# A change to a kernel

A Trainium2 kernel in raw Bass. Each change is traced through the code before it is run; then its result is given, and at the end why.

## The inputs

The reference program's inputs, by name, type and shape:

~~~text
x: float32 [8, 256, 128]
ctx_512: float32 [8, 64, 64]
g_xattn: float32 [1]
g_ffn: float32 [1]
L0_xattn_Wk: float32 [128, 128]
L0_xattn_bk: float32 [128]
L0_xattn_Wq: float32 [128, 128]
L0_xattn_bq: float32 [128]
L0_xattn_Wv: float32 [128, 128]
L0_xattn_bv: float32 [128]
L0_xattn_Wck: float32 [64, 128]
L0_xattn_bck: float32 [128]
L0_xattn_Wcq: float32 [128, 128]
L0_xattn_bcq: float32 [128]
L0_xattn_Wcv: float32 [64, 128]
L0_xattn_bcv: float32 [128]
L0_xattn_Wp: float32 [128, 128]
L0_xattn_bp: float32 [128]
L0_ffn_Wr: float32 [128, 8]
L0_ffn_br: float32 [8]
L0_ffn_ln_g: float32 [128]
L0_ffn_ln_b: float32 [128]
L0_ffn_W1: float32 [8, 128, 512]
L0_ffn_b1: float32 [8, 512]
L0_ffn_W2: float32 [8, 512, 128]
L0_ffn_b2: float32 [8, 128]
~~~

## The kernel

This version passes the check below. Parts that the changes do not touch are left out, as marked.

~~~python
from contextlib import ExitStack
import concourse.bass as bass
from concourse import mybir
ALU = mybir.AluOpType
ACT = mybir.ActivationFunctionType
AX_X = mybir.AxisListType.X
F32 = mybir.dt.float32
BF16 = mybir.dt.bfloat16
I32 = mybir.dt.int32
U32 = mybir.dt.uint32
P = 128
B = 8
T = 256
TC = 64
C = 128
H = 16
D = C // H
NP = H // 2
NT = B * T // P
# ... lines 20 to 25 left out
R = 2 * D
NS = 2
SHIFT = 3 * R
QROWS, KROWS = 4 * R, 3 * R
# ... lines 30 to 33 left out
RING = 3
VW = 48
NBLK = NT + E - 1
STRIDE = B * T + P
# ... lines 38 to 40 left out
def build(nc, a, out):
    nchunk = 4
    CT = 4
    with ExitStack() as ctx:
        def sb(name, shape, dt=F32):
            return ctx.enter_context(nc.sbuf_tensor(name, shape, dt))
        def sem(name):
            return ctx.enter_context(nc.semaphore(name))
        def buf(b):
            return int(isinstance(b, int) and b == B - 2)
        def dram(name, shape, dt):
            return nc.dram_tensor(name, shape, dt, kind="Internal").ap()
        ps_all = ctx.enter_context(nc.psum_tensor("ps_all", [P, 8 * 512], F32))
        def pb(i, n=1):
            return ps_all[:, 512 * i:512 * (i + n)]
        q_scr = dram("q_scr", [B, 2, QROWS, NP * T], BF16)
        k_scr = dram("k_scr", [B, KROWS, NP * T], BF16)
        kc_scr = dram("kc_scr", [KROWS, NP * B * TC], BF16)
        m_scr = dram("m_scr", [2 * B, NS, 32, P], BF16)
        xs_scr = dram("xs_scr", [NSLOT, XW], F32)
        x_sb = sb("x_sb", [P, NT, C])
# ... lines 62 to 69 stand in the diff
        Vz = sb("Vz", [P, 2, 2, H // 2, VW])
        Vcz = sb("Vcz", [P, 2, NP // 2, 32])
        ident = sb("ident", [P, P])
        ident_bf = sb("ident_bf", [P, P], BF16)
        causal = sb("causal", [P, P], BF16)
        before = sb("before", [P, P], BF16)
        ones_bf = sb("ones_bf", [P, P], BF16)
        half_neg = sb("half_neg", [P, 2 * NT])
        eps2 = sb("eps2", [P, 2])
        wpack = sb("wpack", [P, 5 * C + E])
        w_q = wpack[:, 0:3 * C].rearrange("p (j c) -> p j c", j=3)
        w_v = wpack[:, 3 * C:4 * C]
        w_p = wpack[:, 4 * C:5 * C]
# ... lines 83 to 89 left out
        own_rows = cols[:, 8:10]
        one_rows = cols[:, 10:12]
# ... lines 92 to 97 left out
        att_bias = sb("att_bias", [P, C])
        tanh_g = sb("tanh_g", [P, 2])
        ctx_sb = sb("ctx_sb", [P, 4, TC])
        ctxT = sb("ctxT", [TC, B * TC])
        ctxT2 = sb("ctxT2", [TC, B, 2, TC])
        st6 = sb("st6", [P, NT, 6])
        mv = sb("mv", [P, NT, 2])
        rstd = sb("rstd", [P, NT])
        xh = sb("xh", [P, 2, CT, C])
        xT = sb("xT", [P, 2, CT * P])
        flat = probs[:].rearrange("p n q -> p (n q)")
        w12 = sb("w12", [P, E * F + E * FC * C])
        full = w12[:, 0:1536].rearrange("p (j t) -> p j t", j=3)
# ... lines 111 to 121 stand in the diff
        o_sb = sb("o_sb", [P, 512])
        rec = sb("rec", [P, 32])
        yn = sb("yn", [P, 2, 2, 64])
        y_sb = sb("y_sb", [P, 2, C])
        yT = sb("yT", [P, T])
        xb = sb("xb", [P, 2, C])
        w1 = w12[:, 0:E * F].rearrange("p (e f) -> p e f", e=E)
        w2 = w12[:, E * F:].rearrange("p (e k c) -> p e k c", e=E, k=FC)
        b1_bc = kflat[:, 0:E * F].rearrange("p (e f) -> p e f", e=E)
        b2_bc = kflat[:, E * F:E * F + E * C].rearrange("p (e c) -> p e c", e=E)
        zrow = sb("zrow", [P, XW])
        iota_i = sb("iota_i", [P, 32], I32)
        iota = sb("iota", [P, 32])
# ... lines 135 to 138 left out
        zT = sb("zT", [P, T])
# ... lines 140 to 155 left out
        slot = sb("slot", [P, 2, 2], I32)
# ... lines 157 to 168 left out
        def part(width, n):
            found = [flat[:, at[0] + width * i:at[0] + width * i + width] for i in range(n)]
# ... lines 171 to 178 left out
        s_stand_sp = sem("sp_wait_stands_alone")
# ... lines 180 to 184 left out
        s_zero = sem("operands_zeroed")
# ... lines 186 to 200 left out
        s_st = sem("stats_step")
        s_rstd = sem("rstd_done")
        s_xh = sem("xhat_done")
        s_xTp = sem("xhat_transposed")
        s_xT = sem("xT_copied")
        s_pr = sem("projections_done")
        s_full = sem("projections_copied")
        s_v = sem("values_copied")
        s_pw = [sem(f"pieces_written_{c}") for c in range(4)]
        s_p1 = sem("first_piece_done")
        s_p2 = sem("rest_done")
        s_p2b = sem("second_piece_done")
        s_p3 = sem("third_piece_done")
# ... lines 214 to 220 stand in the diff
        s_mt = sem("maxima_transposed")
        s_n1 = sem("shift1_done")
        s_n2 = sem("shift2_done")
        s_mw = sem("shift_written")
        s_mr = sem("shift_rows_loaded")
        s_stt = sem("scoresT_ready")
        s_exp = sem("exp_done")
        s_sel = sem("probs_masked")
        s_vz = sem("v_blocks_ready")
        s_vcz = sem("vc_blocks_ready")
        s_pv = sem("pv_done")
        s_osb = sem("o_copied")
        s_ot = sem("o_transposed")
# ... lines 234 to 272 left out
        def score_banks(hf, j):
            if isinstance(hf, int) and hf < 3:
# ... lines 275 to 283 left out
        NLD = 3
        def dead_slots(eng, experts):
            eng.wait_ge(s_slot, 1)
            for e in experts:
                row = eng.value_load(fill_i[0:1, e:e + 1], min_val=0, max_val=E * STRIDE)
                eng.dma_start(xs_scr[bass.ds(row, P)], zrow[:]).then_inc(s_dead, 16)
        @block.sync
        def _(sp):
# ... lines 292 to 297 left out
            sp.wait_ge(s_zero, 1)
            for ty in range(2):
                sp.dma_start(q_scr[:, ty, SHIFT:QROWS, :].rearrange("b r t -> r b t"),
                             zrows[0:R].unsqueeze(1).to_broadcast([R, B, NP * T])).then_inc(s_init, 16)
            def write_context_keys():
                sp.wait_ge(s_kcp, 4)
                sp.dma_start(kc_scr.rearrange("(i r) (n t) -> (r n) i t", i=3, n=NP), cpiece).then_inc(s_kcw, 16)
            def load_context_keys():
                sp.wait_ge(s_kcw, 16)
                for run in KRUNS:
                    sp.dma_start(Kc0[run[0]:run[0] + run[2]], kc_scr[run[1]:run[1] + run[2]]).then_inc(s_kcl, 16)
            def write_pieces(c):
                for j in range(3):
                    sp.wait_ge(s_p3, 3 * c + j + 1)
                    for bb in range(2):
                        b = 2 * c + bb
                        dst = k_scr[b] if j == 1 else q_scr[b, j // 2, 0:SHIFT]
                        sp.dma_start(dst.rearrange("(i r) (n t) -> (r n) i t", i=3, n=NP),
                                     piece[c % 2][:, j, :, bb * T:(bb + 1) * T]).then_inc(s_pw[c], 16)
            def load(b):
# ... lines 318 to 332 stand in the diff
                                 .rearrange("o y r t -> r (o y) t")).then_inc(s_ldq, 16)
            def shifts(hf, b, half):
                sp.wait_ge(s_n2, hf + 1)
                sp.sem_inc(s_stand_sp, 1)
                sp.dma_start(m_scr[bass.ds(hf, 1)].rearrange("o i r q -> r (o i) q"), shift[:]).then_inc(s_mw, 16)
                sp.wait_ge(s_mw, 16 * (hf + 1))
                sp.sem_inc(s_stand_sp, 1)
                sp.dma_start(QQ[SHIFT:SHIFT + 2 * NS, bass.ds(b % RING, 1), :, 4 * half:4 * half + 4, :]
                             .rearrange("i o y n t -> i (o y) (n t)"),
                             m_scr[bass.ds(hf, 1)].rearrange("o i (h y r) q -> (o i h) y (r q)", h=2, y=2)
# ... lines 343 to 358 stand in the diff
            load(2)
            shifts(0, 0, 0)
            write_pieces(3)
            shifts(1, 0, 1)
            sp.wait_ge(s_pw[3], 16 * 6)
            sp.wait_ge(s_io, 4)
            sp.dma_start(xs_scr[E * STRIDE:NSLOT], zrow[:]).then_inc(s_xsz, 16)
            def body(b, ld, m0, m1):
                if ld:
                    sp.wait_ge(s_stt, 8 * b)
                    sp.sem_inc(s_stand_sp, 1)
                    load(b + 2)
# ... lines 371 to 381 left out
            sp.wait_ge(s_stt, 8 * B)
            sp.dma_start(kflat[:, 0:E * (F + C)], a["bpack"].partition_broadcast(P)).then_inc(s_eb, 16)
            dead_slots(sp, range(E // 2))
            def load_block(j, v):
                if not isinstance(j, int) or j >= U:
                    sp.wait_ge(s_yc, 2 * (j - U) + 2)
                    sp.sem_inc(s_stand_sp, 1)
                row = sp.value_load(row_i[0:1, bass.ds(j, 1)], min_val=0, max_val=E * STRIDE)
                sp.dma_start(rx[v], xs_scr[bass.ds(row, P)]).then_inc(s_rx[v], 16)
# ... lines 391 to 403 left out
        def _(pool):
            pool.memset(ident[:], 0.0).then_inc(s_cst, 1)
            pool.memset(causal[:], 0.0).then_inc(s_cst, 1)
            pool.memset(before[:], 1.0).then_inc(s_cst, 1)
            pool.memset(half_neg[:], -0.5).then_inc(s_cst, 1)
            pool.memset(ones_bf[:], 1.0).then_inc(s_cst, 1)
            pool.memset(eps2[:], EPS).then_inc(s_cst, 1)
            pool.wait_ge(s_cst, 6)
            pool.affine_select(out=ident[:], in_=ident[:], compare_op=ALU.not_equal, fill=1.0, base=0,
                               pattern=[[-1, P]], channel_multiplier=1).then_inc(s_cst, 1)
            pool.affine_select(out=causal[:], in_=causal[:], compare_op=ALU.is_ge, fill=NEG, base=0,
                               pattern=[[-1, P]], channel_multiplier=1).then_inc(s_cst, 1)
            pool.affine_select(out=before[:], in_=before[:], compare_op=ALU.is_gt, fill=0.0, base=0,
                               pattern=[[1, P]], channel_multiplier=-1).then_inc(s_cst, 1)
            pool.wait_ge(s_cst, 9)
# ... lines 419 to 424 stand in the diff
                pool.tensor_tensor(rstd[:, sl], rstd[:, sl], half_neg[:, 0:CT], ALU.pow).then_inc(s_rstd, 1)
# ... lines 426 to 438 stand in the diff
                    if j == 0 and c >= 2:
                        pool.wait_ge(s_pw[c - 2], 16 * 6)
                    pool.tensor_tensor(piece[c % 2][:, j, last, :], rest[:, j, :], piece[c % 2][:, j, 1, :],
                                       ALU.subtract).then_inc(s_p3, 1)
                if c == 0:
                    pool.memset(M[:], 0.0).then_inc(s_zero, 1)
                    pool.memset(Vz[:], 0.0).then_inc(s_zero, 1)
                    pool.memset(Vcz[:], 0.0).then_inc(s_zero, 1)
                    pool.wait_ge(s_zero, 7)
                    pool.memset(Vz[:, :, :, :, 24:25], 1.0).then_inc(s_zero, 1)
                    pool.memset(Vcz[0:64, :, :, 8:9], 1.0).then_inc(s_zero, 1)
                    pool.wait_ge(s_zero, 9)
                    pool.memset(Vcz[64:128, :, :, 24:25], 1.0).then_inc(s_zero, 1)
# ... lines 452 to 457 stand in the diff
                    pool.memset(zrow[:], 0.0).then_inc(s_io, 1)
                    pool.wait_ge(s_io, 3)
                    pool.memset(zrow[:, XW - 1:XW].bitcast(I32), DEAD).then_inc(s_io, 1)
                    pool.iota(region_i[:], pattern=[[STRIDE, E]], base=0, channel_multiplier=0).then_inc(s_io, 1)
                    pool.tensor_copy(iota[:], iota_i[:]).then_inc(s_io, 1)
            def v_blocks(hf, b, half):
                if not isinstance(hf, int) or hf >= 2:
                    pool.wait_ge(s_pv, hf - 1)
                    pool.sem_inc(s_stand_pool, 1)
                pool.tensor_copy(Vz[:, half, :, :, 16:24],
                                 v_all[:, bass.ds(2 * b, 2), 64 * half:64 * half + 64]
                                 .rearrange("p k (h d) -> p k h d", d=D)).then_inc(s_vz, 1)
            def select(b, k):
                pool.wait_ge(s_exp, 8 * b + k + 1)
                pool.sem_inc(s_stand_pool, 1)
# ... lines 473 to 475 left out
            def y_sum(hf, half):
                pool.wait_ge(s_yn, hf + 1)
                if half == 0 and (not isinstance(hf, int) or hf >= 2):
                    pool.wait_ge(s_yt, bass_half(hf))
                pool.tensor_tensor(y_sb[:, :, 64 * half:64 * half + 64], yn[:, 0], yn[:, 1], ALU.add).then_inc(s_y, 1)
            def bass_half(hf):
                return hf // 2
            def ffn_norm(b):
# ... lines 484 to 487 left out
                if not isinstance(b, int) or b >= 1:
                    pool.wait_ge(s_xn, 2 * b)
                pool.tensor_tensor(rs[:, 1, :], mvz[:, :, 1], rs[:, 0, :], ALU.mult).then_inc(s_zr, 1)
                pool.wait_ge(s_zr, n0 + 2)
                pool.tensor_tensor(rs[:, 1, :], rs[:, 1, :], rs[:, 0, :], ALU.mult).then_inc(s_zr, 1)
                pool.wait_ge(s_zr, n0 + 3)
                pool.tensor_tensor(rs[:, 1, :], rs[:, 1, :], eps2[:], ALU.add).then_inc(s_zr, 1)
                pool.wait_ge(s_zr, n0 + 4)
                pool.tensor_tensor(rs[:, 1, :], rs[:, 1, :], half_neg[:, 0:2], ALU.pow).then_inc(s_zr, 1)
            def record(b):
                pool.wait_ge(s_xn, 2 * b + 2)
                pool.sem_inc(s_stand_pool, 1)
                pool.tensor_copy(rcd[:, buf(b), :, C:2 * C], x_sb[:, bass.ds(2 * b, 2), :]).then_inc(s_xc, 1)
            def scatter(b):
                pool.wait_ge(s_xc, b + 1)
                pool.sem_inc(s_stand_pool, 1)
                pool.wait_ge(s_rt, NRT * b + NRT)
                pool.sem_inc(s_stand_pool, 1)
                for t in range(2):
                    pool.indirect_dma_start(out=xs_scr, out_offset=bass.IndirectOffsetOnAxis(
                        ap=slot[:, buf(b), t:t + 1].bitcast(U32), axis=0), in_=rcd[:, buf(b), t, :], in_offset=None
                        ).then_inc(s_sc[buf(b)], 16)
            def body(b, prev3, prev2, prev, cur):
                for k in range(NP):
# ... lines 512 to 525 left out
                    if prev:
                        if k == 3:
                            y_sum(2 * b - 1, 1)
                        if k == 4:
                            if not isinstance(b, int) or b >= 2:
                                pool.wait_ge(s_x1, b - 1)
                            pool.sem_inc(s_stand_pool, 1)
                            pool.tensor_tensor(
                                xb[:], x_sb[:, bass.ds(2 * b - 2, 2), :],
                                att_bias[:].unsqueeze(1).to_broadcast([P, 2, C]), ALU.add).then_inc(s_xb, 1)
            pool.wait_ge(s_zero, 10)
# ... lines 537 to 547 left out
            def write_out(j, v):
                pool.wait_ge(s_yc, 2 * j + 2)
                pool.sem_inc(s_stand_pool, 1)
                pool.indirect_dma_start(out=out, out_offset=bass.IndirectOffsetOnAxis(
                    ap=yg[v][:, C:C + 1].bitcast(U32), axis=0), in_=yg[v][:, 0:C], in_offset=None,
                    bounds_check=B * T - 1, oob_is_err=False).then_inc(s_yw[v], 16)
# ... lines 554 to 561 left out
        def _(act):
# ... lines 563 to 575 left out
            for c in range(nchunk):
# ... lines 577 to 592 left out
                if c == 0:
                    act.wait_ge(s_kcps, 1)
                    act.activation(cfull, pb(6), ACT.Identity, bias=b_col[:, 3:4]).then_inc(s_kcf, 1)
            def exp(b, k):
                act.wait_ge(s_stt, 8 * b + k + 1)
                if not isinstance(b, int) or b >= 1:
                    act.wait_ge(s_pv, 2 * b - 1 + k // 4)
                act.activation(probs[:, k, :], pb(2 + 2 * (k % 2), 2), ACT.Exp).then_inc(s_exp, 1)
            def vc_blocks(hf, b, half):
                if not isinstance(hf, int) or hf >= 2:
                    act.wait_ge(s_pv, hf - 1)
                for hh in range(2):
                    pr = slice(64 * hh, 64 * hh + 64)
                    act.copy(
                        Vcz[pr, half, :, 16 * hh:16 * hh + 8],
                        vc_all[pr, bass.ds(b, 1), 64 * half:64 * half + 64]
                        .rearrange("p o (n s d) -> p (o n) s d", s=2, d=D)[:, :, hh, :]).then_inc(s_vcz, 1)
            def shift1(hf):
                act.wait_ge(s_mt, hf + 1)
                if not isinstance(hf, int) or hf >= 1:
                    act.wait_ge(s_mw, 16 * hf)
                act.activation(shift[:, 0, :], pb(7)[0:32, 0:P], ACT.Copy, scale=-1.0).then_inc(s_n1, 1)
            def o_copy(hf):
                act.wait_ge(s_pv, hf + 1)
                if not isinstance(hf, int) or hf >= 1:
                    act.wait_ge(s_ot, hf)
                act.copy(o_sb[:], pb(6)).then_inc(s_osb, 1)
            def yT_copy(b):
                act.wait_ge(s_yt, b + 1)
                act.copy(yT[:], pb(7)[:, 0:T]).then_inc(s_yts, 1)
            def zT_copy(b):
                act.wait_ge(s_zTp, b + 1)
                act.copy(zT[:], pb(7)[:, 0:T]).then_inc(s_zT, 1)
            def body(b, prev2, prev, cur, m):
                for k in range(NP):
# ... lines 628 to 649 left out
            def xn_norm(b):
                act.wait_ge(s_zr, 5 * b + 5)
                if isinstance(b, int) and b == B - 1:
                    act.wait_ge(s_sc[0], 32 * (b - 1))
                elif not isinstance(b, int) or 1 <= b < B - 2:
# ... lines 655 to 661 left out
            act.wait_ge(s_zero, 10)
# ... lines 663 to 674 left out
            def block_T(j, v):
                act.wait_ge(s_gT, j + 1)
                if not isinstance(j, int) or j >= 2:
                    act.wait_ge(s_h, j - 1)
                act.activation(xnT[v], pb(6 + v)[:, 0:P], ACT.Identity, bias=ln_b, scale=ln_g).then_inc(s_gTc, 1)
            def hidden_T(j, v):
                act.wait_ge(s_hT, j + 1)
                if not isinstance(j, int) or j >= 2:
                    act.wait_ge(s_yp, j - 1)
                act.activation(hidT[v], pb(2 + v), ACT.Relu).then_inc(s_hTc, 1)
            def step(j, n, first, last):
                if not last:
                    block_T(j + 1, (n + 1) % 2)
                if not first:
                    hidden_T(j - 1, (n + 1) % 2)
            block_T(0, 0)
            for n in range(U):
                step(n, n, n == 0, False)
            with act.Fori(1, NBLK // U) as i:
                for n in range(U):
                    step(U * i + n, n, False, False)
            for j in range(NBLK - NBLK % U, NBLK):
                step(j, j % U, False, j == NBLK - 1)
# ... lines 698 to 711 stand in the diff
                for t in range(CT * c, CT * c + CT):
                    ins = dve.bn_stats(st6[:, t, :], x_sb[:, t, :])
                ins.then_inc(s_st, 1)
                dve.wait_ge(s_st, 3 * c + 1)
                for t in range(CT * c, CT * c + CT):
                    ins = dve.bn_aggr(mv[:, t, :], st6[:, t, :])
                ins.then_inc(s_st, 1)
                dve.wait_ge(s_st, 3 * c + 2)
                dve.tensor_scalar(rstd[:, sl], mv[:, sl, 1], EPS, None, ALU.add).then_inc(s_st, 1)
            def xhat(c):
                dve.wait_ge(s_rstd, c + 1)
                if c >= 2:
                    dve.wait_ge(s_xTp, c - 1)
                for i in range(CT):
                    t = CT * c + i
                    ins = dve.tensor_scalar(xh[:, c % 2, i, :], x_sb[:, t, :], mv[:, t, 0:1], rstd[:, t:t + 1],
                                            ALU.subtract, ALU.mult)
# ... lines 729 to 744 left out
            dve.tensor_scalar(b_col[:, 0:1], b_col[:, 0:1], SCALE, None, ALU.mult).then_inc(s_wp, 1)
            dve.tensor_scalar(b_col[:, 2:3], b_col[:, 2:3], SCALE, None, ALU.mult).then_inc(s_wp, 1)
# ... lines 747 to 750 left out
            dve.tensor_tensor(bvs[:], bv_col[:, 0:1], bv_col[:, 1:2], ALU.add).then_inc(s_bvs, 1)
            dve.tensor_scalar(w_p, w_p, tanh_g[:, 0:1], None, ALU.mult).then_inc(s_wp, 1)
            dve.tensor_scalar(bp_bc, bp_bc, tanh_g[:, 0:1], None, ALU.mult).then_inc(s_wp, 1)
            dve.wait_ge(s_bvs, 1)
            dve.tensor_copy(bvs_w[:], bvs[:, 0:1].to_broadcast([P, P])).then_inc(s_bvs, 1)
            stats(2)
            stats(3)
            for c in range(nchunk):
# ... lines 759 to 762 left out
                if c == 0:
                    dve.wait_ge(s_vcps, 1)
                    dve.tensor_copy(vc_all[:, 0:4, :], pb(7).rearrange("p (b c) -> p b c", b=4)).then_inc(s_vc, 1)
                    dve.wait_ge(s_kcf, 1)
                    dve.tensor_copy(cpiece[:, 2, :], cfull).then_inc(s_kcp, 1)
                    dve.wait_ge(s_kcp, 1)
                    dve.tensor_tensor(cfull, cfull, cpiece[:, 2, :], ALU.subtract).then_inc(s_kcp, 1)
                    dve.wait_ge(s_kcp, 2)
                    dve.tensor_copy(cpiece[:, 1, :], cfull).then_inc(s_kcp, 1)
                    dve.wait_ge(s_kcp, 3)
                    dve.tensor_tensor(cpiece[:, 0, :], cfull, cpiece[:, 1, :], ALU.subtract).then_inc(s_kcp, 1)
                if c == 1:
                    dve.wait_ge(s_vcps, 2)
                    dve.tensor_copy(vc_all[:, 4:8, :], pb(6).rearrange("p (b c) -> p b c", b=4)).then_inc(s_vc, 1)
# ... lines 777 to 783 stand in the diff
                                          own_rows[:, h:h + 1], one_rows[:, h:h + 1], ALU.mult,
                                          ALU.add).then_inc(s_kcpad, 1)
            def reduce(hf, j):
                g = 4 * hf + j
                at = score_banks(hf, j)[0]
                for i in range(2):
                    dve.wait_ge(s_s, 2 * g + i + 1)
                    dve.tensor_reduce(top[:, j, 8 * i:8 * i + 8], pb(at[i]).rearrange("p (g k) -> p g k", k=64), AX_X,
                                      ALU.max).then_inc(s_red, 1)
            def maxima(hf):
                Mv = M[:, 0:32].rearrange("p (h y n u) -> p y h n u", y=2, h=2, n=4)
                dve.wait_ge(s_red, 8 * hf + 8)
                if not isinstance(hf, int) or hf >= 1:
# ... lines 797 to 805 left out
            def shift2(hf):
                dve.wait_ge(s_n1, hf + 1)
                dve.scalar_tensor_tensor(out=shift[:, 1, :], in0=pb(7)[0:32, 0:P], scalar=-1.0,
                                         in1=shift[:, 0, :], op0=ALU.mult, op1=ALU.subtract).then_inc(s_n2, 1)
            def normalise(hf):
# ... lines 811 to 814 left out
                if not isinstance(hf, int) or hf >= 1:
                    dve.wait_ge(s_y, hf)
                dve.tensor_tensor(yn[:].rearrange("p y u (g d) -> p (y u g) d", d=D), O[:, :, 0:8],
                                  rec[:].unsqueeze(2).to_broadcast([P, 32, D]), ALU.mult).then_inc(s_yn, 1)
            def x1(b):
                dve.wait_ge(s_att, b + 1)
                dve.wait_ge(s_xb, b + 1)
                dve.tensor_tensor(x_sb[:, bass.ds(2 * b, 2), :], pb(7)[:, 0:2 * C]
                                  .rearrange("p (u c) -> p u c", u=2), xb[:], ALU.add).then_inc(s_x1, 1)
            def ffn_stats(b):
                at = 3 * b
                dve.wait_ge(s_x1, b + 1)
                for i in range(2):
                    ins = dve.bn_stats(st6z[:, i, :], x_sb[:, bass.ds(2 * b + i, 1), :].rearrange("p o c -> p (o c)"))
                ins.then_inc(s_zst, 1)
                dve.wait_ge(s_zst, at + 1)
                dve.sem_inc(s_stand_dve, 1)
# ... lines 832 to 835 left out
                dve.tensor_scalar(rs[:, 0, :], mvz[:, :, 1], EPS, None, ALU.add).then_inc(s_zst, 1)
            def z_norm(b):
                dve.wait_ge(s_zr, 5 * b + 1)
                if not isinstance(b, int) or b >= 1:
                    dve.wait_ge(s_xn, 2 * b)
                for i in range(2):
                    dve.tensor_scalar(z[:, i, :], x_sb[:, bass.ds(2 * b + i, 1), :].rearrange("p o c -> p (o c)"),
                                      mvz[:, i, 0:1], rs[:, 0, i:i + 1], ALU.subtract, ALU.mult).then_inc(s_z, 1)
            def logits(b):
                dve.wait_ge(s_lgp, b + 1)
                dve.tensor_tensor(logit[:],
                                  pb(7)[:, 0:2 * E].rearrange("p (t e) -> p t e", t=2),
                                  br_bc.unsqueeze(1).to_broadcast([P, 2, E]), ALU.add).then_inc(s_lg, 1)
            two = lambda v: v.unsqueeze(1).to_broadcast([P, 2, E])
            each = lambda v: v.unsqueeze(2).to_broadcast([P, 2, E])
            def choose(b, n):
# ... lines 852 to 861 left out
                if n == 4:
                    dve.wait_ge(s_rt, at + 3)
                    dve.tensor_tensor(ties[:], ties[:], two(desc[:]), ALU.mult).then_inc(s_rt, 1)
# ... lines 865 to 870 left out
            def place(b, n):
                at = NRT * b
                if n == 7:
                    dve.wait_ge(s_ge, b + 1)
                    dve.tensor_reduce(gate[:], work[:], AX_X, ALU.add).then_inc(s_rt, 1)
# ... lines 876 to 878 left out
                if n == 9:
                    dve.wait_ge(s_rt, at + 8)
                    if isinstance(b, int) and b != B - 2:
                        dve.wait_ge(s_xn, 2 * b + 2)
                    dve.tensor_scalar(rcd[:, buf(b), :, 2 * C], gate[:], tanh_g[:, 1:2], None, ALU.mult).then_inc(s_rt, 1)
                if n == 10:
                    dve.wait_ge(s_rkp, b + 1)
                    dve.tensor_tensor(pos[:], pb(7)[:, P:P + 2 * E].rearrange("p (t e) -> p t e", t=2), two(fill[:]),
                                      ALU.add).then_inc(s_rt, 1)
                if n == 11:
                    dve.wait_ge(s_rt, at + 10)
                    dve.tensor_tensor(fill[:], fill[:], pb(7)[:, P + 2 * E:P + 3 * E], ALU.add).then_inc(s_rt, 1)
                if n == 12:
                    dve.wait_ge(s_rt, at + 10)
                    dve.tensor_tensor(pos[:], pos[:], onehot[:], ALU.mult).then_inc(s_rt, 1)
                if n == 13:
                    dve.wait_ge(s_rt, at + 12)
                    dve.tensor_reduce(slot_f[:], pos[:], AX_X, ALU.add).then_inc(s_rt, 1)
                if n == 14:
                    dve.tensor_copy(rcd[:, buf(b), :, 2 * C + 1].bitcast(I32), tok[:]).then_inc(s_rt, 1)
                if n == 15:
                    dve.wait_ge(s_rt, at + 14)
                    dve.tensor_scalar(tok[:], tok[:], float(T), None, ALU.add).then_inc(s_rt, 1)
                if n == 16:
                    dve.wait_ge(s_rt, at + 13)
                    dve.tensor_copy(slot[:, buf(b)], slot_f[:]).then_inc(s_rt, 1)
            def body(b, prev3, prev2, prev, p1a, p1b):
                for k in range(NP):
                    if prev3:
                        for n in ((7,), (8,), (12,), (13, 14), (15, 16))[k] if k < 5 else ():
                            place(b - 3, n)
                    if (p1a and k < 4) or (p1b and k >= 4):
                        reduce(2 * b + 3 + k // 4, k % 4)
                    if prev and k == 0:
                        normalise(2 * b - 2)
                    if prev2 and k == 0:
                        ffn_stats(b - 2)
                    if prev2 and k == 1:
# ... lines 917 to 924 stand in the diff
                        logits(b - 2)
                    if p1a and k == 5:
                        shift2(2 * b + 3)
                    if prev and k == 7:
                        x1(b - 1)
                    if (p1a and k == 3) or (p1b and k == 7):
                        maxima(2 * b + 3 + k // 4)
                    if prev3 and k == 1:
                        for n in (9, 10, 11):
                            place(b - 3, n)
                    if prev2:
                        for n in ((1,), (2, 3), (4,), (5, 6))[k - 4] if k >= 4 else ():
                            choose(b - 2, n)
            for hf in range(3):
                for j in range(4):
                    reduce(hf, j)
# ... lines 941 to 948 stand in the diff
            dve.tensor_copy(tok[:], tok_i[:]).then_inc(s_pre, 1)
            dve.tensor_copy(region[:], region_i[:]).then_inc(s_pre, 1)
            dve.tensor_copy(fill[:], region_i[:]).then_inc(s_pre, 1)
            dve.tensor_scalar(iota_p[:], iota[:], float(P), None, ALU.mult).then_inc(s_pre, 1)
            dve.wait_ge(s_pre, 5)
            body(0, False, False, False, True, True)
            body(1, False, False, True, True, True)
            body(2, False, True, True, True, True)
            with dve.Fori(3, 6) as b:
                body(b, True, True, True, True, True)
            body(6, True, True, True, True, False)
            body(7, True, True, True, False, False)
# ... lines 961 to 970 left out
            did(dve.tensor_tensor(over[:], count[:].unsqueeze(2).to_broadcast([P, E, NT]),
                                  iota_p[:, 0:NT].unsqueeze(1).to_broadcast([P, E, NT]), ALU.is_gt))
            did(dve.tensor_reduce(nblk[:], over[:], AX_X, ALU.add))
            a_, b_ = nblk, nb[0]
            for sh in (1, 2, 4):
                dve.tensor_copy(b_[:, 0:sh], a_[:, 0:sh]).then_inc(s_rt, 1)
                step[0] += 1
                did(dve.tensor_tensor(b_[:, sh:E], a_[:, sh:E], a_[:, 0:E - sh], ALU.add))
                a_, b_ = b_, nb[1] if b_ is nb[0] else nb[0]
            did(dve.tensor_tensor(passed[:], iota[:, 0:NBLK].unsqueeze(2).to_broadcast([P, NBLK, E]),
                                  a_[:].unsqueeze(1).to_broadcast([P, NBLK, E]), ALU.is_ge))
            did(dve.tensor_reduce(own_f[:], passed[:], AX_X, ALU.add))
            did(dve.tensor_scalar(own_f[:], own_f[:], float(E - 1), None, ALU.min))
            did(dve.tensor_copy(owner[:], own_f[:]))
            did(dve.tensor_scalar(jump[:], nblk[:], -float(P), float(STRIDE), ALU.mult, ALU.add))
            did(dve.tensor_tensor(passed[:], passed[:], jump[:].unsqueeze(1).to_broadcast([P, NBLK, E]), ALU.mult))
            did(dve.tensor_reduce(row_f[:], passed[:], AX_X, ALU.add))
            did(dve.tensor_tensor(row_f[:], row_f[:], iota_p[:, 0:NBLK], ALU.add))
            did(dve.tensor_scalar(row_f[:], row_f[:], float(E * STRIDE), None, ALU.min))
            dve.tensor_copy(row_i[:], row_f[:]).then_inc(s_slot, 1)
            def bias1(j, n):
                e = dve.value_load(owner[0:1, bass.ds(j, 1)], min_val=0, max_val=E - 1)
                dve.wait_ge(s_h, j + 1)
                if not isinstance(j, int) or j >= 2:
                    dve.wait_ge(s_hT, j - 1)
                dve.tensor_tensor(hid[n % 2], pb(n % 2), b1_bc[:, bass.ds(e, 1), :].rearrange("p o f -> p (o f)"),
                                  ALU.add).then_inc(s_hc, 1)
            def bias2(j, v, turn):
                e = dve.value_load(owner[0:1, bass.ds(j, 1)], min_val=0, max_val=E - 1)
                dve.wait_ge(s_yp, j + 1)
                dve.tensor_tensor(yb[v % 2], pb(4 + v % 2)[:, 0:C], b2_bc[:, bass.ds(e, 1), :]
                                  .rearrange("p o f -> p (o f)"), ALU.add).then_inc(s_yb, 1)
                if not isinstance(turn, int) or turn >= 1:
# ... lines 1004 to 1006 left out
                dve.scalar_tensor_tensor(out=yg[v][:, 0:C], in0=yb[v % 2], scalar=rx[v][:, 2 * C:2 * C + 1],
                                         in1=rx[v][:, C:2 * C], op0=ALU.mult, op1=ALU.add).then_inc(s_yc, 1)
# ... lines 1009 to 1026 left out
        def _(pe):
# ... lines 1028 to 1057 left out
                ins.then_inc(s_pr, 1)
                if c == 0:
                    pe.wait_ge(s_ctxs, 3)
                    pe.matmul(pb(6), w_ck, ctxT[:], start=True, stop=True).then_inc(s_kcps, 1)
                    context_values(0, 7)
                if c == 1:
                    pe.wait_ge(s_kcf, 1)
                    context_values(1, 6)
                    pe.wait_ge(s_bvs, 2)
                    pe.wait_ge(s_wp, 4)
                    pe.wait_ge(s_vc, 1)
                    pe.matmul(pb(7)[:, 0:C], bvs_w[:], w_p, start=True, stop=True).then_inc(s_bmm, 1)
            def pass1(hf, b, half, j):
# ... lines 1071 to 1077 stand in the diff
                mask = causal[:].unsqueeze(1).to_broadcast([P, 2, P])
                b0, b1 = pb(at[0]), pb(at[1])
                if before_it is not None:
                    pe.wait_ge(s_red, 2 * before_it + 1)
                pe.matmul(b0, q2[:, P:T], k2, start=True, stop=True)
                pe.matmul(b0.rearrange("p (h t) -> p h t", h=2)[:, :, P:T], ident_bf[:], mask, start=False, stop=True,
                          skip_group_check=True).then_inc(s_s, 1)
                if before_it is not None:
                    pe.wait_ge(s_red, 2 * before_it + 2)
                pe.matmul(b1[:, 0:256], q2[:, 0:P], k2[:, :, 0:P], start=True, stop=False)
                pe.matmul(b1[:, 0:256].rearrange("p (h t) -> p h t", h=2), ident_bf[:], mask, start=False, stop=True)
                pe.matmul(b1[:, 256:384], qc2[:, 0:P], kc2, start=True, stop=True)
                pe.matmul(b1[:, 384:512], qc2[:, P:T], kc2, start=True, stop=True).then_inc(s_s, 1)
            def pass2(b, k):
                g = 8 * b + k
                if not isinstance(b, int) or g >= 2:
                    pe.wait_ge(s_exp, g - 1)
                else:
                    pe.wait_ge(s_red, 2 * (9 + g) + 2)
# ... lines 1097 to 1103 stand in the diff
                for hh in range(2):
                    pe.matmul(b0[:, T * hh:T * hh + T], k2[:, hh, 0:P], q2, start=True, stop=True)
                    pe.matmul(b1[:, T * hh:T * hh + P], k2[:, hh, P:T], q2[:, P:T], start=True, stop=True)
                pe.matmul(b1.rearrange("p (g q) -> p g q", q=256)[:, :, P:256], Kc[:, bass.ds(k * B + b, 1)].rearrange("p o h t -> p (o h t)"),
                          qc2.rearrange("p (g q) -> p g q", q=P), start=True, stop=True).then_inc(s_stt, 1)
            def pv(hf, half):
                pe.wait_ge(s_sel, 4 * hf + 4)
                pe.wait_ge(s_vz, hf + 1)
                pe.wait_ge(s_vcz, 2 * hf + 2)
                if not isinstance(hf, int) or hf >= 1:
                    pe.wait_ge(s_osb, hf)
                O = pb(6)
                for step in range(5):
                    for q in range(4):
                        rows = slice(32 * q, 32 * q + 32)
# ... lines 1119 to 1125 left out
                        win = slice(16, 48) if hh == 0 else slice(0, 32)
                        lhs = Vz[:, half, kb, 2 * q + hh, win]
                        if kb == 0:
                            pe.matmul(O[rows, 0:T], lhs, pr[:, T * hh:T * hh + T], start=(hh == 0),
                                      stop=(hh == 1))
                        else:
                            pe.matmul(O[rows, P:T], lhs, pr[:, 512 + T * hh:512 + T * hh + P], start=False,
# ... lines 1133 to 1163 left out
                pe.wait_ge(s_rt, NRT * b + 6)
                prefix, total = pb(7)[:, P:P + 2 * E], pb(7)[:, P + 2 * E:P + 3 * E]
                pe.matmul(prefix[:, 0:E], before[:], onehot[:, 0, :], start=True, stop=True)
                pe.matmul(prefix[:, E:2 * E], before[:], onehot[:, 1, :], start=True, stop=False)
                pe.matmul(prefix[:, E:2 * E], ones_bf[:], onehot[:, 0, :], start=False, stop=True)
                pe.matmul(total, ones_bf[:], onehot[:, 0, :], start=True, stop=False)
                pe.matmul(total, ones_bf[:], onehot[:, 1, :], start=False, stop=True).then_inc(s_rkp, 1)
            def body(b, prev3, prev2, prev, cur, p1a, p1b):
                for k in range(NP):
                    if cur:
                        pass2(b, k)
                    if p1a and k < 4:
                        pass1(2 * b + 3, b + 1, 1, k)
# ... lines 1177 to 1183 stand in the diff
                            pe.wait_ge(s_x1, b - 1)
                        o_T(2 * b - 2)
                    if prev and k == 1:
                        pv(2 * b - 1, 1)
                    if prev and k == 1:
                        pe.wait_ge(s_yn, 2 * b - 1)
                    if prev3 and k == 1:
                        if not prev2:
                            pe.wait_ge(s_lg, b - 2)
                        counts(b - 3)
                    if p1a and k == 1:
                        max_T(2 * b + 2)
                    if prev3 and k == 2:
# ... lines 1197 to 1223 left out
                            pe.wait_ge(s_n2, 3)
                        max_T(2 * b + 3)
                    if prev and k == 6:
                        if p1a:
                            pe.wait_ge(s_n2, 2 * b + 4)
                        else:
                            pe.wait_ge(s_lg, b - 1)
                        y_T(b - 1)
                    if prev and k == 7:
                        project(b - 1)
            pe.wait_ge(s_abias, 1)
            pe.wait_ge(s_vc, 2)
            pe.wait_ge(s_kcpad, 2)
# ... lines 1237 to 1243 stand in the diff
                for j in range(4):
                    pass1(hf, hf // 2, hf % 2, j)
                    if hf and j == 1:
                        if hf == 2:
                            pe.wait_ge(s_n2, 1)
                        max_T(hf - 1)
            pe.wait_ge(s_n2, 2)
            body(0, False, False, False, True, True, True)
            body(1, False, False, True, True, True, True)
            body(2, False, True, True, True, True, True)
            with pe.Fori(3, 6) as b:
                body(b, True, True, True, True, True, True)
            body(6, True, True, True, True, True, False)
# ... lines 1257 to 1260 left out
            def block_T(j, v, turn):
                pe.wait_ge(s_rx[v], 16 * (turn + 1))
                if not isinstance(j, int) or j >= 2:
                    pe.wait_ge(s_gTc, j - 1)
                pe.transpose(pb(6 + v % 2)[:, 0:P], rx[v][:, 0:C], ident[:]).then_inc(s_gT, 1)
            def expert(j):
                return pe.value_load(owner[0:1, bass.ds(j, 1)], min_val=0, max_val=E - 1)
            def hidden(j, n, e):
                pe.wait_ge(s_gTc, j + 1)
                if not isinstance(j, int) or j >= 2:
                    pe.wait_ge(s_hc, j - 1)
                pe.matmul(pb(n % 2), xnT[n % 2], w1[:, bass.ds(e, 1), :].rearrange("p o f -> p (o f)"),
                          start=True, stop=True).then_inc(s_h, 1)
            def hidden_T(j, v):
                pe.wait_ge(s_hc, j + 1)
                if not isinstance(j, int) or j >= 2:
# ... lines 1277 to 1280 left out
            def outp(j, v, e):
                pe.wait_ge(s_hTc, j + 1)
                if not isinstance(j, int) or j >= 2:
                    pe.wait_ge(s_yb, j - 1)
                for k in range(FC):
                    ins = pe.matmul(pb(4 + v)[:, 0:C], hidT[v][:, P * k:P * k + P],
                                    w2[:, bass.ds(e, 1), k, :].rearrange("p o c -> p (o c)"),
                                    start=(k == 0), stop=(k == FC - 1))
                ins.then_inc(s_yp, 1)
            def step(j, n, turn, e):
# ... lines 1291 to 1294 left out
                if not isinstance(j, int) or j < NBLK - 1:
                    block_T(j + 1, (n + 1) % U, turn + (n + 1) // U)
                if not isinstance(j, int) or j >= 1:
                    hidden_T(j - 1, (n + 1) % 2)
                if n < U - 1 and not (isinstance(j, int) and j == NBLK - 1):
                    e[n + 1] = expert(j + 1)
                if not isinstance(j, int) or j >= 2:
# ... lines 1302 to 1316 left out
def _by_row(w):
    return w.reshape(-1, NP, 2, D).transpose(0, 3, 2, 1).reshape(-1, C)
def kernel(**inputs):
    import numpy as np
    import concourse.bacc as bacc
    from concourse.bass_utils import run_bass_kernel_spmd as run
# ... lines 1323 to 1328 left out
    ones = np.stack([(rows % 2 == h) & (rows >= SHIFT) & (rows < SHIFT + 2 * NS) for h in range(2)], 1).astype(np.float32)
    arrays = {
        "x": inp["x"].reshape(B * T, C), "ctx": inp["ctx_512"].reshape(B * TC, TC),
# ... lines 1332 to 1345 left out
    out = nc.dram_tensor("out", [B * T, C], F32, kind="ExternalOutput").ap()
    build(nc, aps, out)
    r = run(nc, [{"in_" + k: v for k, v in arrays.items()}], core_ids=[0])
    return r.results[0]["out"].reshape(B, T, C)
~~~

## The check

Each version is built for the chip and then run in the instruction-level simulator with its race detector on. The run must end, and the outputs must be finite and agree with the reference within bounds. A version can fail by a data race, a semaphore race, a deadlock, NaN or inf, wrong values, a read of memory that it has not written, or a refusal by the build. The simulator fills memory that was never written with NaN and refuses most reads of bytes that still belong to an earlier tile.

## Change 1, to the kernel above

~~~diff
--- before.py
+++ after.py
@@ -62,8 +62,7 @@
         rcd = sb("rcd", [P, 2, 2, XW])
         v_all = sb("v_all", [P, NT, C])
         vc_all = sb("vc_all", [P, B, C])
-        K = sb("K", [P, RING, NP, 2, T], BF16)
-        K0 = sb("K0", [P, NP * T], BF16)
+        K = sb("K", [P, RING, 2, NP, T], BF16)
         QQ = sb("QQ", [P, RING, 2, NP, T], BF16)
         Kc = sb("Kc", [P, NP * B, 2, TC], BF16)
         probs = sb("probs", [P, NP, 1024])
@@ -111,11 +110,12 @@
         rest = w12[:, 1536:3072].rearrange("p (j t) -> p j t", j=3)
         piece = [w12[:, 3072 + 2304 * i:5376 + 2304 * i].bitcast(BF16).rearrange("p (j i t) -> p j i t", j=3, i=3)
                  for i in range(2)]
-        kflat = K[:].rearrange("p r n h t -> p (r n h t)").bitcast(F32)
-        cfull = kflat[:, 2048:2560]
-        cpiece = kflat[:, 2560:3328].bitcast(BF16).rearrange("p (i t) -> p i t", i=3)
-        zrows = kflat[:, 0:NP * T // 2].bitcast(BF16)
-        Kc0 = kflat[:, 4096:6144].bitcast(BF16)
+        zrows = flat[:, 0:NP * T // 2].bitcast(BF16)
+        cfull = flat[:, 1024:1536]
+        cpiece = flat[:, 1536:2304].bitcast(BF16).rearrange("p (i t) -> p i t", i=3)
+        Kc0 = flat[:, 2304:4352].bitcast(BF16)
+        orows = flat[:, 4352:5376].bitcast(BF16)
+        kflat = K[:].rearrange("p r h n t -> p (r h n t)").bitcast(F32)
         top = sb("top", [P, NP // 2, 16])
         M = sb("M", [P, P])
         shift = sb("shift", [32, NS, P], BF16)
@@ -214,7 +214,8 @@
         s_kcpad = sem("context_keys_padded")
         s_ldq = sem("queries_loaded")
         s_ldk = sem("keys_loaded")
-        s_pad = sem("keys_padded")
+        s_ones = sem("ones_made")
+        s_kone = sem("shift_rows_of_keys_written")
         s_s = sem("scores_ready")
         s_red = sem("scores_reduced")
         s_m = sem("maxima_step")
@@ -318,15 +319,14 @@
                 if not isinstance(b, int) or b >= 1:
                     sp.wait_ge(s_ldq, 16 * NLD * b)
                     sp.sem_inc(s_stand_sp, 1)
-                    sp.wait_ge(s_ldk, 16 * NLD * b)
-                    sp.sem_inc(s_stand_sp, 1)
-                if not isinstance(b, int) or b >= 1:
-                    sp.wait_ge(s_pad, 2 * b)
+                    sp.wait_ge(s_ldk, 32 * NLD * b)
                     sp.sem_inc(s_stand_sp, 1)
                 for run in KRUNS:
-                    sp.dma_start(K0[run[0]:run[0] + run[2], :],
-                                 k_scr[bass.ds(b, 1), run[1]:run[1] + run[2]].rearrange("o r t -> r (o t)")
-                                 ).then_inc(s_ldk, 16)
+                    for h in range(2):
+                        sp.dma_start(K[run[0] + h:run[0] + run[2]:2, bass.ds(b % RING, 1), h, :, :]
+                                     .rearrange("r o n t -> r (o n t)"),
+                                     k_scr[bass.ds(b, 1), run[1] + h:run[1] + run[2]:2].rearrange("o r t -> r (o t)")
+                                     ).then_inc(s_ldk, 16)
                 for run in QRUNS:
                     sp.dma_start(QQ[run[0]:run[0] + run[2], bass.ds(b % RING, 1)].rearrange("r o y n t -> r (o y) (n t)"),
                                  q_scr[bass.ds(b, 1), :, run[1]:run[1] + run[2], :]
@@ -343,16 +343,24 @@
                              ).then_inc(s_mr, 16)
                 sp.wait_ge(s_mr, 16 * (hf + 1))
                 sp.sem_inc(s_stand_sp, 1)
+            def shift_rows(slots):
+                for h in range(2):
+                    sp.dma_start(K[SHIFT + h:SHIFT + 2 * NS:2, slots, h, :, :].rearrange("r s n t -> r s (n t)"),
+                                 orows[0:NS].unsqueeze(1).to_broadcast([NS, slots.stop - slots.start, NP * T])
+                                 ).then_inc(s_kone, 16)
+            sp.wait_ge(s_ones, 1)
+            sp.wait_ge(s_zero, 4)
+            shift_rows(slice(0, 1))
             write_pieces(0)
             write_context_keys()
             sp.wait_ge(s_init, 32)
-            sp.wait_ge(s_zero, 4)
             sp.wait_ge(s_pw[0], 16 * 6)
             load(0)
             load_context_keys()
             write_pieces(1)
             write_pieces(2)
-            sp.wait_ge(s_zero, 12)
+            sp.wait_ge(s_zero, 14)
+            shift_rows(slice(1, RING))
             load(1)
             for c in range(1, nchunk - 1):
                 sp.wait_ge(s_pw[c], 16 * 6)
@@ -419,6 +427,8 @@
             pool.tensor_copy(ident_bf[:], ident[:]).then_inc(s_cst, 1)
             def qq0(i):
                 return QQ[:, i].rearrange("p y n t -> p (y n t)").bitcast(F32)
+            def kz(i):
+                return K[:, i].rearrange("p h n t -> p (h n t)").bitcast(F32)
             def rstd_of(c):
                 sl = slice(CT * c, CT * c + CT)
                 pool.wait_ge(s_st, 3 * (c + 1))
@@ -426,13 +436,14 @@
             rstd_of(0)
             for c in range(nchunk):
                 if c == 0:
-                    pool.memset(kflat[:, 0:NP * T // 2], 0.0).then_inc(s_zero, 1)
+                    pool.memset(flat[:, 0:NP * T // 2], 0.0).then_inc(s_zero, 1)
                     rstd_of(1)
                     pool.memset(Kc0.bitcast(F32), 0.0).then_inc(s_zero, 1)
                     rstd_of(2)
                     rstd_of(3)
                     pool.memset(qq0(0), 0.0).then_inc(s_zero, 1)
-                    pool.memset(K0[:].bitcast(F32), 0.0).then_inc(s_zero, 1)
+                    pool.memset(kz(0), 0.0).then_inc(s_zero, 1)
+                    pool.memset(orows[0:32], 1.0).then_inc(s_ones, 1)
                 for j in range(3):
                     last = 0 if j == 1 else 2
                     pool.wait_ge(s_p2b, 3 * c + j + 1)
@@ -452,6 +463,8 @@
                     pool.wait_ge(s_zero, 10)
                     pool.memset(qq0(1), 0.0).then_inc(s_zero, 1)
                     pool.memset(qq0(2), 0.0).then_inc(s_zero, 1)
+                    pool.memset(kz(1), 0.0).then_inc(s_zero, 1)
+                    pool.memset(kz(2), 0.0).then_inc(s_zero, 1)
                 if c == 1:
                     pool.iota(iota_i[:], pattern=[[1, 32]], base=0, channel_multiplier=0).then_inc(s_io, 1)
                     pool.iota(tok_i[:], pattern=[[P, 2]], base=0, channel_multiplier=1).then_inc(s_io, 1)
@@ -698,14 +711,6 @@
             hidden_T(NBLK - 1, (NBLK - 1) % 2)
         @block.vector
         def _(dve):
-            def pad_keys(b):
-                dve.wait_ge(s_ldk, 16 * NLD * (b + 1))
-                if not isinstance(b, int) or b >= RING:
-                    dve.wait_ge(s_stt, 8 * (b - RING) + 8)
-                for h in range(2):
-                    dve.tensor_scalar(K[:, bass.ds(b % RING, 1), :, h, :].rearrange("p o n t -> p (o n) t"),
-                                       K0[:].rearrange("p (n t) -> p n t", n=NP), own_rows[:, h:h + 1],
-                                       one_rows[:, h:h + 1], ALU.mult, ALU.add).then_inc(s_pad, 1)
             def stats(c):
                 sl = slice(CT * c, CT * c + CT)
                 dve.wait_ge(s_x[c], 16)
@@ -777,7 +782,6 @@
                     dve.wait_ge(s_bmm, 1)
                     dve.tensor_tensor(att_bias[:], pb(7)[:, 0:C], bp_bc, ALU.add).then_inc(s_abias, 1)
                 if c == 2:
-                    pad_keys(0)
                     dve.wait_ge(s_kcl, 16 * 3)
                     for h in range(2):
                         dve.tensor_scalar(Kc[:, :, h, :], Kc0.rearrange("p (n t) -> p n t", t=TC),
@@ -917,8 +921,6 @@
                         z_norm(b - 2)
                     if p1a and k == 1:
                         shift2(2 * b + 2)
-                    if p1b and k == 2:
-                        pad_keys(b + 2)
                     if prev and k == 3:
                         normalise(2 * b - 1)
                     if prev2 and k == 4:
@@ -941,8 +943,6 @@
                     if hf and j == 2:
                         shift2(hf - 1)
                 maxima(hf)
-                if hf == 0:
-                    pad_keys(1)
                 split(nchunk - 1, (hf,))
             dve.wait_ge(s_io, 6)
             dve.tensor_scalar(desc[:], iota[:, 0:E], -1.0, float(E), ALU.mult, ALU.add).then_inc(s_pre, 1)
@@ -1071,7 +1071,7 @@
                 hp = 4 * half + j
                 at, before_it = score_banks(hf, j)
                 slot = bass.ds(b % RING, 1)
-                k2 = K[:, slot, hp].rearrange("p o h t -> p (o h) t")
+                k2 = K[:, slot, :, hp].rearrange("p o h t -> p (o h) t")
                 q2 = QQ[:, slot, 0, hp].rearrange("p o t -> p (o t)")
                 qc2 = QQ[:, slot, 1, hp].rearrange("p o t -> p (o t)")
                 kc2 = Kc[:, bass.ds(hp * B + b, 1)].rearrange("p o h t -> p (o h t)")
@@ -1097,7 +1097,7 @@
                 if k % 4 == 0:
                     pe.wait_ge(s_mr, 16 * (2 * b + k // 4 + 1))
                 slot = bass.ds(b % RING, 1)
-                k2 = K[:, slot, k].rearrange("p o h t -> p (o h) t")
+                k2 = K[:, slot, :, k].rearrange("p o h t -> p (o h) t")
                 q2 = QQ[:, slot, 0, k].rearrange("p o t -> p (o t)")
                 qc2 = QQ[:, slot, 1, k].rearrange("p o t -> p (o t)")
                 b0, b1 = pb(2 + 2 * (k % 2)), pb(3 + 2 * (k % 2))
@@ -1177,7 +1177,7 @@
                     if p1b and k >= 4:
                         if k == 4:
                             pe.wait_ge(s_ldq, 16 * NLD * (b + 3))
-                            pe.wait_ge(s_pad, 2 * (b + 3))
+                            pe.wait_ge(s_ldk, 32 * NLD * (b + 3))
                         pass1(2 * b + 4, b + 2, 0, k - 4)
                     if prev and k == 0:
                         if prev2:
@@ -1237,7 +1237,8 @@
             for hf in range(3):
                 if hf % 2 == 0:
                     pe.wait_ge(s_ldq, 16 * NLD * (hf // 2 + 1))
-                    pe.wait_ge(s_pad, 2 * (hf // 2 + 1))
+                    pe.wait_ge(s_ldk, 32 * NLD * (hf // 2 + 1))
+                    pe.wait_ge(s_kone, 32 * (hf // 2 + 1))
                 if hf == 1:
                     pe.wait_ge(s_full, 3 * nchunk)
                     pe.wait_ge(s_v, nchunk)
~~~

### Trace

1. The diff, hunk by hunk.
 - Buffers: `K` becomes `[P, RING, 2, NP, T]`, with h outside n. `K0` is removed.
 - Aliases: `zrows`, `cfull`, `cpiece`, `Kc0` and a new `orows` move into `flat` (the `probs` bytes). `kflat` follows the new order of `K`.
 - Semaphores: `s_pad` is removed; `s_ones` and `s_kone` are added.
 - `load`: six strided key DMAs go straight into `K`, counted `32 * NLD` per batch.
 - `shift_rows` is added on SP and called for slot 0 and then for slots 1 and 2. The `s_zero` wait becomes 14.
 - Pool: `kz(0)`, `kz(1)`, `kz(2)` and `orows` are memset.
 - Vector: `pad_keys` and its three calls are removed.
 - PE: `k2` is indexed `[:, slot, :, hp]`, and the waits on `s_pad` become waits on `s_ldk` and `s_kone`.

2. Do the aliases in `flat` overlap each other? `flat` has 8 x 1024 = 8192 floats. The ranges are `zrows` 0:1024, `cfull` 1024:1536, `cpiece` 1536:2304, `Kc0` 2304:4352 and `orows` 4352:5376. As bf16, `zrows` and `orows` are 2048 wide, which is NP*T. `cpiece` is 1536 bf16, which is 3 x 512. They are disjoint and the sizes fit. Other early users of `flat`, if any, lie in lines left out.

3. Can the first `exp` overwrite them too early? `exp(0, 0)` waits `s_stt` 1, which PE raises in `body(0)`.
 - PE earlier executes `pe.wait_ge(s_kcpad, 2)`, so the vector engine has read `Kc0`. That follows `s_kcl` 48, which follows SP's wait on `s_kcw` 16, so `cpiece` has been read as well.
 - `zrows`: SP waits `s_init` 32 before `load(0)`, and PE waits for `load(0)`.
 - `orows`: PE waits `s_kone` 64 at hf = 2. Four DMAs of 16 make 64, so all have ended. This closes.

4. Space: `K` keeps its size and `K0` gives back 4 KiB per partition, so usage falls.

5. Pool counts on `s_zero`: `zrows` 1, `Kc0` 2, `qq0(0)` 3, `kz(0)` 4; `M`, `Vz`, `Vcz` reach 7; the two ones columns reach 9, and the last reaches 10. Then `qq0(1)` 11, `qq0(2)` 12, `kz(1)` 13, `kz(2)` 14. SP's waits of 4 and 14 name the right memsets. `kz(i)` covers 2*8*256 bf16 = 2048 floats, one whole slot. `orows[0:32]` is written before `s_ones`, and only partitions 0 and 1 are read.

6. Does the earlier SP wait deadlock? `s_ones` and `s_zero` 4 come before Pool's first `s_p2b` wait. They need only `rstd_of(0..3)`, hence `stats(0..3)`. `write_pieces(0)` waits `s_p3`, which is later on Pool anyway. The printed lines show no cycle.

7. Values in `K`. For h = 0, `shift_rows` writes rows 48 and 50 in plane 0; for h = 1, rows 49 and 51 in plane 1. This equals `ones`: `(rows % 2 == h) & (rows >= SHIFT) & (rows < SHIFT + 2 * NS)`. `load` writes rows `run[0] + h` step 2 into plane h. `_by_row` orders rows as (d, h), so parity is h provided run starts are even. `KRUNS` is left out. Rows of the other parity stay zero from the memset, and refills touch the same rows each time. The partition step is in dim 0 of the DMA pattern, which is where the Trainium skill says a DMA takes partitions from.

8. PE operands. `k2` is [P, 2, 256] with h stride 2048 elements, and `k2[:, :, 0:P]` and `k2[:, hh, 0:P]` still select the same keys. The moving size is 512 columns, one bank. No accumulation group changes.

9. `s_ldk`: six DMAs of 16 give 96 per batch. `load(1)` first waits 96 and `load(2)` waits 192. PE waits 96 at hf = 0, 192 at hf = 2, and `96 * (b + 3)` in the body: 288 at b = 0, 576 at b = 3. Slot reuse: `load(b + 2)` at b = 1 writes slot 0 after `s_stt` 8, when batch 0 is finished. At b = 4 it writes slot 0 after 32, when batch 3 is finished. At the end `bpack` enters `kflat` after `s_stt` 64. Removing `pad_keys` leaves no wait on `s_pad`. Every later load is separated from the previous one by SP's own wait on the full count, so the count stays unambiguous.

10. Does `s_kone` have the same protection? Call one issues DMAs A0 and A1 (slot 0), call two B0 and B1 (slots 1 and 2), each `.then_inc(s_kone, 16)`. PE executes `pe.wait_ge(s_kone, 32 * (hf // 2 + 1))`, 32 at hf = 0 and 64 at hf = 2. The wait of 32 is meant for A0 and A1. Between the two calls SP runs `write_pieces(0)`, `write_context_keys()`, the waits on `s_init` and `s_pw[0]`, `load(0)`, `load_context_keys()`, `write_pieces(1)`, `write_pieces(2)` and the wait on `s_zero` 14. None of them waits on `s_kone`.

11. Could one of those waits order A0 and A1 indirectly? `s_p3`, `s_zero` and `s_kcp` come from Pool and the vector engine, `s_pw` and `s_kcw` from other DMAs. The only printed reader of `s_kone` is PE at hf = 0 and hf = 2, and SP waits on nothing PE raises after hf = 0 before call two. So B0 is issued with no wait on `s_kone` behind A1.

12. Does sharing the SP queue order the completions? The Trainium skill's page on DMA says completion is not FIFO per issuing engine, and that with two DMAs in flight on one semaphore a threshold can be passed using the later one's increments. As far as waits on `s_kone` show, 32 can be reached from A0 plus B0, with A1 not counted. PE's wait would then count B0's increment in A1's place. In practice A1 is long done, but no wait by SP on `s_kone` proves it. The 64 at hf = 2 is the full total and is sound.

13. Weighing. The layout, counts, zeroing and alias lifetimes close on the printed lines. The open fault is the wait of 32 on `s_kone`, which increments from the second `shift_rows` call can help meet. It is present in program order whatever the timing, so a detector that checks ordering should meet it at PE's hf = 0 wait. An unordered write and read of slot 0, if there is one, ranks second. The forecast is a semaphore race. The remaining doubt is whether the detector judges by order or by the schedule that happened.

Verdict before the run: it fails with a semaphore race (chance of passing: 20 in 100).

### Result

The version failed with a semaphore race.

~~~text
SemaphoreRace: SP (I-113) increments semaphore 145:shift_rows_of_keys_written from 32 to 48 and is not ordered after PE (I-3717)'s wait for it >= 32, which can be met by SP (I-66) (incremented it to 16), SP (I-67) (incremented it to 32) and also by SP (I-67) (incremented it to 32) and this update: on hardware the wait may pass after either.
~~~

## Trying a fix

Steps 10 to 12 found this: I-66 and I-67 are A0 and A1, the SP update from 32 to 48 is I-113 from the second `shift_rows` call, and PE's I-3717 is the wait at hf = 0. SP must wait for 32 on `s_kone` before that call.

~~~diff
--- before.py
+++ after.py
@@ -361,4 +361,5 @@
             write_pieces(2)
             sp.wait_ge(s_zero, 14)
+            sp.wait_ge(s_kone, 32)
             shift_rows(slice(1, RING))
             load(1)
~~~

Only the first call's two DMAs can meet the new SP wait, so both later increments follow the increments that PE's 32 counts. The 64 at hf = 2 stays the full total. No deadlock is added, since those DMAs depend only on waits SP has passed. The remaining risk is a second fault hidden by this one: early users of `flat` in left-out lines, run parity in `KRUNS`, or a new alias. The printed counts close, so a pass is likely. Chance of passing: 83 in 100.

The patched version passed the check.

The run confirms that one SP wait for 32, placed before the second `shift_rows` call, ends the race; the patched version was not run on a chip. It cures the fault and keeps the whole change. The wait could stand anywhere between the two calls. The hidden faults feared in left-out lines did not show in this run.

## Why change 1 failed

The rule behind the message: an increment that could help meet a wait must be ordered after that wait, or after the increments that the wait counted. Before the change no DMA wrote the shift rows of `K`. `pad_keys` wrote them on the vector engine, which raised `s_pad` itself, two increments per batch in its own order, and PE waited for `2 * (hf // 2 + 1)`.

By the Trainium skill's DMA page, DMAs in flight sharing a semaphore can fill each other's counts, and the issuing sequencer posts 16 − k at once. With two-row patterns k is likely 2, so 14 of I-113's 16 come at its issue, but SP issues it only after its wait of 96 on `s_pw[0]`. Not run on a chip.

The trace in hindsight. The forecast was right, and steps 10 to 12 decided it. The message confirms the kind of fault in step 12, but not the same pair: it sets the second call's first DMA beside A1, leaving A0 open, where step 12 pairs it with A0. Step 12's "In practice A1 is long done" is a guess there, but in the run I-67 had taken `s_kone` to 32 before I-113's update. Steps 2 and 7 lean on left-out lines (other users of `flat`, `KRUNS`). The patched version keeps the new layout, the aliases and the `s_zero` wait of 14, and it passed the check. The second fault that step 13 feared, the unordered write and read of slot 0, was not reported there either.

To carry over. When one DMA semaphore serves two batches of transfers and a consumer waits for the first batch's total, check that the second batch cannot be issued before the first has been waited for, either by the issuer or by another engine with the issuer ordered after that wait; otherwise, to the detector, its increments may help meet the wait.
